# A change to a kernel

A Trainium2 kernel in raw Bass. Each change is traced through the code before it is run; then its result is given, and at the end why.

## The inputs

From the reference program:

~~~python
kernel_name = 'mk_vit_tower_postln_d2_tok_img1024_r4_d89858'
~~~

The reference program's inputs, by name, type and shape:

~~~text
x: float32 [16, 96, 96, 3]
L0_tok_W_proj: float32 [256, 768]
L0_tok_b_proj: float32 [256]
L0_tok_pos_emb: float32 [36, 256]
L0_attn_Wk: float32 [256, 256]
L0_attn_Wq: float32 [256, 256]
L0_attn_Wv: float32 [256, 256]
L0_attn_Wu: float32 [256, 256]
L0_attn_kln_w: float32 [16]
L0_attn_kln_b: float32 [16]
L0_attn_qln_w: float32 [16]
L0_attn_qln_b: float32 [16]
L0_ffn_cn_w1: float32 [256, 256]
L0_ffn_cn_b1: float32 [256]
L0_ffn_cn_w2: float32 [256, 128]
L0_ffn_cn_b2: float32 [128]
L0_ffn_cn_w3: float32 [128, 64]
L0_ffn_cn_b3: float32 [64]
L0_ffn_cn_w4: float32 [64, 1]
L0_ffn_cn_b4: float32 [1]
L0_ffn_gc_w1: float32 [256, 128]
L0_ffn_gc_b1: float32 [128]
L0_ffn_gc_w2: float32 [128, 64]
L0_ffn_gc_b2: float32 [64]
L0_ffn_gc_w3: float32 [64, 1]
L0_ffn_gc_b3: float32 [1]
L0_ffn_adaptive_range: float32 [1]
L1_attn_Wq: float32 [256, 256]
L1_attn_bq: float32 [256]
L1_attn_Wk: float32 [256, 256]
L1_attn_bk: float32 [256]
L1_attn_Wv: float32 [256, 256]
L1_attn_bv: float32 [256]
L1_attn_Wo: float32 [256, 256]
L1_attn_bo: float32 [256]
L1_ffn_Wr: float32 [256, 64]
L1_ffn_br: float32 [64]
L1_ffn_Wup: float32 [64, 256, 64]
L1_ffn_bup: float32 [64, 64]
L1_ffn_Wgate: float32 [64, 256, 64]
L1_ffn_bgate: float32 [64, 64]
L1_ffn_Wdown: float32 [64, 64, 256]
L1_ffn_bdown: float32 [64, 256]
~~~

## The kernel

This version passes the check below. Parts that the changes do not touch are left out, as marked.

~~~python
from contextlib import ExitStack
import numpy as np
import concourse.bass as bass
from concourse import mybir
F32 = mybir.dt.float32
F32R = mybir.dt.float32r
ALU = mybir.AluOpType
ACT = mybir.ActivationFunctionType
AX = mybir.AxisListType
P = 128
B, SEQ, E = 16, 36, 256
NT = B * SEQ
HALF = NT // 2
EC = E // P
# ... lines 15 to 20 left out
PAIRS = B // 2
# ... lines 22 to 32 left out
CYCLES = 3
# ... lines 34 to 74 left out
    half = HD // 2
# ... lines 76 to 87 left out
def build(nc, d, out):
    ctx = ExitStack()
    with ctx:
# ... lines 91 to 94 left out
        ps = ctx.enter_context(nc.psum_tensor("ps", [P, 8, 512], F32))
# ... lines 96 to 114 left out
        ha = sb("ha", [P, EC, NT])
        hb = sb("hb", [P, EC, NT])
        res = sb("res", [P, EC, NT])
        xc = sb("xc", [P, EC, NT])
# ... lines 119 to 132 left out
        sq = part(tmp, 0, EC, NT)
        sd = part(tmp, EC * NT, EC, NT)
        rs = part(tmp, 2 * EC * NT, EC, NT)
# ... lines 136 to 147 left out
        cx = sb("cx", [P, EC, NT])
# ... lines 149 to 153 left out
        gsum = sb("gsum", [P, EC, B])
        gg1 = sb("gg1", [P, B])
        gg2 = sb("gg2", [64, B])
        gth = sb("gth", [P, B])
        gco = sb("gco", [P, 2])
# ... lines 159 to 198 left out
        before = xc[:].rearrange("p c n -> p (c n)")[:, 0:2 * NT - NX]
# ... lines 200 to 208 left out
        def C(name, rows=P):
            a, n = CST[name]
            return cst[0:rows, a:a + n]
        def par_col(name, rows=P):
            return par[0:rows, PCOL[name]:PCOL[name] + 1]
# ... lines 214 to 220 left out
        s_ld_gc = sem("s_ld_gc")
# ... lines 222 to 254 left out
        s_s_read = sem("s_s_read")
        s_sub_ready = sem("s_sub_ready")
# ... lines 257 to 264 left out
        s_u_psum = sem("s_u_psum")
        s_r_ready = sem("s_r_ready")
        s_mean_psum = sem("s_mean_psum")
        s_xc_ready = sem("s_xc_ready")
        s_sqn_ready = sem("s_sqn_ready")
        s_var_psum = sem("s_var_psum")
        s_sdn_ready = sem("s_sdn_ready")
        s_x_ready = sem("s_x_ready")
        s_pool_ready = sem("s_pool_ready")
        s_gsum_ready = sem("s_gsum_ready")
        s_g1p = sem("s_g1p")
        s_g1r = sem("s_g1r")
        s_g2p = sem("s_g2p")
        s_g2r = sem("s_g2r")
        s_g3p = sem("s_g3p")
        s_g3r = sem("s_g3r")
        s_l1p = sem("s_l1p")
        s_l1r = sem("s_l1r")
# ... lines 283 to 288 left out
        s_f_ready = sem("s_f_ready")
# ... lines 290 to 333 left out
        def hs_(half):
            return slice(half * HALF, (half + 1) * HALF)
        def split(ap):
            return ap.rearrange("p (b t) -> p b t", t=SEQ)
        @block.sync
        def _(sp):
            sp.dma_start(cst[:], d["cst"]).then_inc(s_ld_cst, 16)
            sp.dma_start(par[:], d["par"]).then_inc(s_ld_par, 16)
            sp.dma_start(wa0[:, 0:2], d["wa0"][:, 0:2]).then_inc(s_ld_a0k, 16)
            for i in range(3):
                sp.dma_start(w_proj[:, 2 * i:2 * i + 2], d["w_proj"][:, 2 * i:2 * i + 2]).then_inc(s_ld_x[i], 16)
                sp.dma_start(patches[:, 2 * i:2 * i + 2], d["patches"][:, 2 * i:2 * i + 2]).then_inc(s_ld_x[i], 16)
            sp.dma_start(posb[:], d["pos"]).then_inc(s_ld_pos, 16)
            sp.dma_start(wa0[:, 2:4], d["wa0"][:, 2:4]).then_inc(s_ld_a0v, 16)
            sp.dma_start(cw[:], d["cw"]).then_inc(s_ld_cn, 16)
            sp.dma_start(gw[:], d["gw"]).then_inc(s_ld_gc, 16)
            sp.dma_start(wr[:], d["wr"]).then_inc(s_ld_wr, 16)
            sp.dma_start(br[:], d["br"]).then_inc(s_ld_wr, 16)
            sp.dma_start(bdown[:], d["bdown"]).then_inc(s_ld_misc, 16)
            sp.dma_start(bup[:], d["bup"]).then_inc(s_ld_misc, 16)
# ... lines 354 to 360 stand in the diff
                sp.dma_start(fs_dram[:, hs_(half)], fst[NX * half:NX * half + NX, :]).then_inc(s_fs_stored, 16)
            sp.wait_ge(s_fs_stored, 32)
            fs_rows = fs_dram.rearrange("(p j) n -> j p n", j=2)
            for f in range(XP // FP):
                if f >= FB:
                    sp.wait_ge(s_hw_ready, FP * (f - FB + 1))
                for j in range(2):
                    sp.dma_start(fb[XH * j:XH * j + XH, f % FB],
                                 fs_rows[j:j + 1, FP * f:FP * f + FP, :].to_broadcast([XH, FP, NT]))\
                      .then_inc(s_fb_ld[f % FB], 16)
            for i in range(TTN):
                sp.wait_ge(s_out_ready, i + 1)
                sp.dma_start(out[i * TT:(i + 1) * TT, :], ofin[:, i, :]).then_inc(s_stored, 16)
            sp.wait_ge(s_stored, 16 * TTN)
# ... lines 375 to 378 left out
        gw1 = gw[:, 0:2 * P].rearrange("p (c n) -> p c n", c=EC)
        gw2 = gw[:, 2 * P:2 * P + 64]
        gw3 = gw[0:64, 2 * P + 64:2 * P + 64 + P]
        def layer_in(layer):
            return ha if layer == 0 else hb
        def pass_io(cy):
            return [(hb, res), (res, xc), (xc, res)][cy]
        @block.tensor
        def _(pe):
            def proj(w, x, bank, half_first=True):
                for half in range(2):
                    for c in range(EC):
                        for k in range(EC):
                            ins = pe.matmul(ps[:, bank + 2 * c + half, 0:HALF], w[:, k, c * P:(c + 1) * P],
                                            x[:, k, hs_(half)], start=(k == 0), stop=(k == EC - 1))
                return ins
            pe.wait_ge(s_ld_cst, 16)
            pe.wait_ge(s_ld_a0k, 16)
            for m in range(2):
                for ci in range(EC):
                    for co_ in range(EC):
                        ins = pe.matmul(ps[:, 4 + m, ci * E + co_ * P:ci * E + co_ * P + P],
                                        wa0[:, m, co_, ci * P:(ci + 1) * P], C("center"), start=True, stop=True)
                ins.then_inc(s_w_psum, 1)
            for k in range(KD):
                if k % 2 == 0:
                    pe.wait_ge(s_ld_x[k // 2], 32)
                for half in range(2):
                    for c in range(EC):
# ... lines 408 to 426 stand in the diff
                def back(m):
                    pe.wait_ge(s_hrs_ready, m + 1)
                    for t in (0, 2, 1, 3):
                        if t == 1:
                            pe.wait_ge(s_back_first, 2 * m + 2)
                        for c in range(EC):
                            ins = pe.matmul(ps[:, 4 * m + 2 * (t // 2) + c, (t % 2) * QT:(t % 2 + 1) * QT],
                                            C("head_back")[32 * t:32 * t + 32, c * P:(c + 1) * P],
                                            hrs[32 * t:32 * t + 32, m], start=True, stop=True)
                        ins.then_inc(s_back_psum if t % 2 else s_back_first, 1)
                if layer == 0:
                    pe.wait_ge(s_w_ready, 2)
                    pe.wait_ge(s_h0_ready, 4)
                    proj(wkc[:, 0], x, 0).then_inc(s_kraw, 1)
                    proj(wkc[:, 1], x, 4).then_inc(s_qraw, 1)
                    for m, (psum, squares) in enumerate(((s_kvar, s_sq_k), (s_qvar, s_sq_q))):
                        pe.wait_ge(squares, 1)
                        pe.wait_ge(s_kcopy, m + 1)
                        buf = sq if m == 0 else sd
                        for t in range(4):
                            for c in range(EC):
                                ins = pe.matmul(ps[32 * t:32 * t + 32, 4 * m, 0:QT],
                                                C("head_rows")[:, 32 * c:32 * c + 32], buf[:, c, t * QT:(t + 1) * QT],
# ... lines 450 to 454 left out
                else:
                    pe.wait_ge(s_ld_a1, 16)
                    for half in range(2):
                        pe.wait_ge(s_x_ready, 3 + half)
# ... lines 459 to 466 left out
                def scores(n, i):
                    if i >= 2:
                        pe.wait_ge(s_s_read if layer == 0 else s_sub_ready, n - 1)
                    for j in range(2):
                        b = 2 * i + j
                        for c in range(EC):
                            ins = pe.matmul(ps[QP * j:QP * j + QP, 2 * (i % 2) + c, 0:HPC * SEQ],
                                            qt[:, c, b * SEQ:b * SEQ + QP], kb[:, c, :, b * SEQ:(b + 1) * SEQ],
                                            start=True, stop=True)
                    ins.then_inc(s_s_psum, 1)
                def values(n, i):
                    if i == 0:
                        pe.wait_ge(s_qhat_ready if layer == 0 else s_qb_ready, 2 + 2 * layer)
                    if n:
                        pe.wait_ge(s_vm_ready, n)
                    for j in range(2):
                        pe.wait_ge(s_xr_ready, 2 * n + j + 1)
                        for k in range(EC):
                            ins = pe.matmul(ps[0:TRI * SEQ, 6, j * E:(j + 1) * E], xr[:, j, k, :], w[:, 2, k, :],
                                            start=(k == 0), stop=(k == EC - 1))
                    ins.then_inc(s_v_psum, 1)
                def turn(i):
                    n = n0 + i
                    if n:
                        pe.wait_ge(s_turned, n + layer)
                    if i < PAIRS:
                        pe.wait_ge(s_p_ready, n + 1)
                        for t in range(NTRI):
                            ins = pe.transpose(ps[0:TRI * SEQ, 4 + t // 3, (t % 3) * P:(t % 3 + 1) * P],
# ... lines 496 to 501 left out
                def weigh(n):
                    pe.wait_ge(s_turned, n + layer + 1)
                    pe.wait_ge(s_vm_ready, n + 1)
                    if n:
                        pe.wait_ge(s_o_ready, n)
                    for j in range(2):
                        for t in range(NTRI):
                            a, b_ = TRI * HD * t, min(TRI * HD * (t + 1), E)
# ... lines 510 to 515 stand in the diff
                for i in range(PAIRS + 2):
                    if i == PAIRS // 2 - 1:
                        pe.wait_ge(s_q_ready, 2 * layer + 2)
                    if i == PAIRS // 2:
                        pe.wait_ge(s_kb2_ready, layer + 1)
                    if i < PAIRS:
                        scores(n0 + i, i)
                    if i >= 1:
# ... lines 524 to 546 stand in the diff
                    u = 2 * cy + half
                    if cy == 0:
# ... lines 549 to 565 stand in the diff
                      .then_inc(s_l3p, 1)
                for half in range(2):
# ... lines 568 to 576 stand in the diff
                    pe.wait_ge(s_sc_ready, 1)
                    for i in range(TTN // 2):
                        ins = pe.transpose(ps[:, 3, i * TT:(i + 1) * TT],
                                           sc[:, i, :, :].rearrange("p h e -> p (h e)"), ident[0:TT, 0:TT])
                    ins.then_inc(s_tr_psum, 1)
                elif step == "shift":
                    pe.wait_ge(s_srt_ready, 1)
                    pe.matmul(ps[0:NX, 2, 0:HALF], ident[:, NX:P], srt[:], start=True, stop=True).then_inc(s_sh_psum, 1)
                elif step == "sums":
                    pe.wait_ge(s_st_ready, 1)
                    pe.matmul(ps[:, 1, 0:2 * NG], both, st[:], start=True, stop=True).then_inc(s_st_psum, 1)
                elif step == "groups":
                    pe.wait_ge(s_dg_ready, 1)
                    for j, bank in enumerate((0, 2)):
                        pe.matmul(ps[:, bank, 0:HALF], C("ones", NX),
                                  dg[:].rearrange("p g e -> p (g e)")[:, hs_(j)], start=True, stop=True)\
                          .then_inc(s_g_psum, 1)
                elif step == "selected":
                    pe.wait_ge(s_d_ready, 2)
                    pe.matmul(ps[:, 1, 0:NG], C("same_expert"), sel[:], start=True, stop=True).then_inc(s_d_psum, 1)
                elif step == "counts":
                    pe.wait_ge(s_cnt_ready, nk)
                    pe.matmul(ps[0:NX, 2, 0:nk], C("same_expert")[:, 0:NX], cnt[:, 0:nk], start=True, stop=True)
                    pe.matmul(ps[NX:P, 2, 0:nk], C("same_expert")[:, NX:P], cnt[:, 0:nk], start=True, stop=False)
                    pe.matmul(ps[NX:P, 2, 0:nk], ident[0:NX, 0:NX], cnt[0:NX, nk:2 * nk], start=False, stop=True)\
                      .then_inc(s_cnt_psum, 1)
                elif step == "total":
                    pe.wait_ge(s_mk_ready, 1)
                    pe.matmul(ps[:, 3, 0:HALF], C("same_half"), msc[:], start=True, stop=True).then_inc(s_sum_psum, 1)
            pe.wait_ge(s_ld_wr, 32)
            pe.wait_ge(s_x_ready, 6)
            for i in range(TTN):
                for k in range(EC):
                    ins = pe.matmul(ps[0:TT, 3, i * NX:(i + 1) * NX], ha[:, k, i * TT:(i + 1) * TT], wr[:, k, :],
# ... lines 611 to 652 left out
            ins.then_inc(s_y_psum, 1)
            pe.wait_ge(s_y_ready, 1)
            for i in range(TTN):
                for c in range(EC):
                    ins = pe.transpose(ps[0:TT, 4 + i // 2, (i % 2) * E + c * P:(i % 2) * E + (c + 1) * P],
                                       res[:, c, i * TT:(i + 1) * TT], ident)
                if i % 2:
                    ins.then_inc(s_yt_psum, 1)
        @block.scalar
# ... lines 662 to 667 stand in the diff
                act.activation(wkc[:, m].rearrange("p c n -> p (c n)"), ps[:, 4 + m, :], ACT.Copy)\
                   .then_inc(s_w_ready, 1)
            def bank4(first, half=None):
# ... lines 671 to 684 stand in the diff
                        for c in range(EC):
                            if layer == 0:
                                ins = act.activation(kb[:, c, h, hs_(half)], kc[:, c, hs_(half)], ACT.Identity,
                                                     bias=scal[:, 1, h:h + 1], scale=scal[:, 0, h:h + 1])
                            else:
                                ins = act.activation(kb[:, c, h, hs_(half)], kc[:, c, hs_(half)], ACT.Copy,
                                                     scale=C("head_of")[:, h:h + 1])
                    return ins
                if layer == 0:
                    act.wait_ge(s_kcopy, 1)
                    act.activation(sq, kc[:], ACT.Square).then_inc(s_sq_k, 1)
                    act.wait_ge(s_kcopy, 2)
                    act.activation(sd, cx[:], ACT.Square).then_inc(s_sq_q, 1)
                    for m, psum in enumerate((s_kvar, s_qvar)):
                        act.wait_ge(psum, 1)
                        act.activation(hsd[:, m], ps[:, 4 * m, 0:QT], ACT.Sqrt, bias=C("eps")).then_inc(s_hsd_ready, 1)
# ... lines 701 to 703 left out
                    for half in range(2):
                        act.wait_ge(s_qhat_ready, half + 1)
                        act.activation(qt[:, :, hs_(half)], cx[:, :, hs_(half)], ACT.Identity, bias=par_col("qln_b"),
                                       scale=par_col("qln_w")).then_inc(s_q_ready, 1)
                else:
                    for half in range(2):
                        for m, (psum, bias, buf) in enumerate(((s_k1_psum, "bk", kc), (s_q1_psum, "bq", cx))):
                            act.wait_ge(psum, half + 1)
                            for c in range(EC):
                                ins = act.activation(buf[:, c, hs_(half)], ps[:, 4 * m + 2 * c + half, 0:HALF],
                                                     ACT.Identity, bias=par_col(bias + ("1" if c else "")))
# ... lines 715 to 717 left out
                n0 = PAIRS * layer
                def exps(n):
                    act.wait_ge(s_sub_ready, n + 1)
                    if n >= 2:
                        act.wait_ge(s_turn_psum, n - 1 + layer)
                        act.wait_ge(s_rs_done, n - 1)
                    act.activation(psb[:, n % 2, 0:HEADS, :], ssb[:, n % 2], ACT.Exp, scale=0.25)\
                       .then_inc(s_p_ready, 1)
                def keep_turned(i):
                    n = n0 + i
                    act.wait_ge(s_turn_psum, n + layer + 1)
                    if i < PAIRS:
                        if n >= 2:
                            act.wait_ge(s_o_psum, n - 1)
                        ins = act.activation(pt[:, n % 2].rearrange("p (a t) q -> p a (t q)", a=2),
                                             ps[0:TRI * SEQ, 4:6, 0:3 * P], ACT.Copy)
                    if i >= 1:
                        for c in range(EC):
                            dst = cx[:, c, 2 * (i - 1) * SEQ:2 * i * SEQ].rearrange("p (j t) -> p j t", j=2)
                            src = ps[:, 4 + c, 3 * P:4 * P].rearrange("p (j q) -> p j q", j=2)[:, :, 0:SEQ]
                            if layer == 0:
                                ins = act.activation(dst, src, ACT.Copy)
                            else:
                                ins = act.activation(dst, src, ACT.Identity, bias=par_col("bv1" if c else "bv"))
                    ins.then_inc(s_turned, 1)
                for i in range(PAIRS + 2):
                    if i >= 1:
                        keep_turned(i - 1)
                    if i < PAIRS:
                        exps(n0 + i)
                    if i == 0:
                        act.wait_ge(s_khat_ready, 2 * layer + 2)
                    if i < 3:
# ... lines 751 to 766 stand in the diff
                    for c in range(EC):
# ... lines 768 to 777 stand in the diff
                                   bias=par_col("cn_b3", 64)).then_inc(s_l3r, 1)
                for half in range(2):
# ... lines 780 to 788 stand in the diff
                if u >= WS:
                    if u - WS < WU:
                        act.wait_ge(s_ug_psum, u - WS + 1)
                    else:
                        act.wait_ge(s_y_psum, u - WS - WU + 1)
                w_ = w_in[:, u].rearrange("p c n -> p (c n)") if u < WU else wdown[:, u - WU]
                act.activation(w_parts[:, u % WS, 0], w_, ACT.Copy).then_inc(s_whi_ready, 1)
            act.wait_ge(s_ld_in, 16)
# ... lines 797 to 808 left out
            for u in range(WU):
# ... lines 810 to 818 left out
                if u % 2 == 0:
                    act.activation(uu[:, p % 2].rearrange("p (h n) -> p h n", h=2), ps[:, bank:bank + 2, 0:HALF],
                                   ACT.Silu, bias=bup[:, p:p + 1]).then_inc(s_ug_ready, 1)
                else:
                    act.activation(vv[:, p % 2].rearrange("p (h n) -> p h n", h=2), ps[:, bank:bank + 2, 0:HALF],
                                   ACT.Identity, bias=bgate[:, p:p + 1]).then_inc(s_ug_ready, 1)
            for p in range(XP):
                if p >= HEAD:
# ... lines 827 to 832 stand in the diff
        def _(pool):
            for j in range(2):
                pool.memset(psb[:, j, HEADS:NTRI * TRI, :], 0.0).then_inc(s_pool_n, 1)
            for layer in range(2):
                x = layer_in(layer)
                if layer == 0:
                    pool.wait_ge(s_h0_ready, 4)
                else:
                    pool.wait_ge(s_x_ready, 4)
                for i in range(PAIRS):
                    if layer and i == 1:
                        def blocks(x):
                            return x[:, :, hs_(1)].rearrange("p c (b t) -> p c b t", t=SEQ)
                        cosb = C("cos").unsqueeze(1).unsqueeze(1).to_broadcast([P, EC, B // 2, SEQ])
                        sinb = C("sin").unsqueeze(1).unsqueeze(1).to_broadcast([P, EC, B // 2, SEQ])
                        pool.wait_ge(s_qswap_ready, 1)
                        pool.tensor_tensor(blocks(ha), blocks(ha), sinb, ALU.mult).then_inc(s_rope_n, 1)
                        pool.tensor_tensor(blocks(cx), blocks(cx), cosb, ALU.mult).then_inc(s_rope_n, 1)
                        pool.wait_ge(s_rope_n, 2)
                        pool.tensor_tensor(qt[:, :, hs_(1)], cx[:, :, hs_(1)], ha[:, :, hs_(1)], ALU.add)\
                            .then_inc(s_q_ready, 1)
                    if layer or i:
                        pool.wait_ge(s_v_psum, PAIRS * layer + i)
                    for j in range(2):
                        b = 2 * i + j
                        rep = x[:, :, b * SEQ:(b + 1) * SEQ].unsqueeze(2).to_broadcast([P, EC, TRI, SEQ])
                        pool.tensor_copy(xr[:, j].rearrange("p k (r t) -> p k r t", r=TRI), rep).then_inc(s_xr_ready, 1)
            pool.wait_ge(s_ld_cst, 16)
            pool.wait_ge(s_x_ready, 6)
            pool.memset(sel[:], 0.0).then_inc(s_pool_n, 1)
            for i, (rows, first) in enumerate(((slice(0, NX), 0), (slice(NX, P), NG - NGH))):
# ... lines 864 to 866 left out
                pool.tensor_copy(before[rows, at:at + NX], C("before")[rows, :]).then_inc(s_pool_n, 1)
                pool.memset(before[rows, at + NX:2 * NT - NX], 0.0).then_inc(s_pool_n, 1)
            pool.wait_ge(s_pool_n, 9)
            def split_weights(u):
                pool.wait_ge(s_whi_ready, u + 1)
                w_ = w_in[:, u].rearrange("p c n -> p (c n)") if u < WU else wdown[:, u - WU]
                pool.tensor_tensor(w_parts[:, u % WS, 1], w_, w_parts[:, u % WS, 0].bitcast(F32), ALU.subtract)\
# ... lines 874 to 876 left out
            for u in range(WU):
                split_weights(u + AHEAD)
                if u % 2:
                    p = u // 2
                    pool.wait_ge(s_ug_ready, u + 1)
                    pool.tensor_tensor(hh[:, p], uu[:, p % 2], vv[:, p % 2], ALU.mult).then_inc(s_hh_ready, 1)
# ... lines 883 to 885 left out
        def _(v):
# ... lines 887 to 890 left out
            def chain(ins):
                mark(ins)
                v.wait_ge(s_dve_n, marked[0])
# ... lines 894 to 897 left out
            chain(v.tensor_scalar(gco[:, 0:1], par_col("cn_b4"), 0.5, None, ALU.mult))
            v.tensor_scalar(gco[:, 1:2], par_col("gc_b3"), 0.5, None, ALU.mult).then_inc(s_pool_ready, 1)
            for c in range(EC):
                mark(v.tensor_scalar(posb[:, c], posb[:, c], par_col("b_proj1" if c else "b_proj"), None, ALU.add))
            v.wait_ge(s_dve_n, marked[0])
            v.wait_ge(s_tok_psum, 1)
            for c in range(EC):
                for half in range(2):
                    v.tensor_tensor(split(ha[:, c, hs_(half)]), split(ps[:, 2 * c + half, 0:HALF]),
                                    posb[:, c].unsqueeze(1).to_broadcast([P, B // 2, SEQ]), ALU.add)\
# ... lines 908 to 928 stand in the diff
                        ins = v.tensor_scalar(scal[:, j], C("head_of"), par_col(col), None, ALU.mult)
                    ins.then_inc(s_scal_ready, 1)
                    v.wait_ge(s_kraw, 1)
                    for c in range(EC):
                        for half in range(2):
                            ins = v.tensor_copy(kc[:, c, hs_(half)], ps[:, 2 * c + half, 0:HALF])
                    ins.then_inc(s_kcopy, 1)
                    v.wait_ge(s_qraw, 1)
                    for c in range(EC):
                        for half in range(2):
                            ins = v.tensor_copy(cx[:, c, hs_(half)], ps[:, 4 + 2 * c + half, 0:HALF])
                    ins.then_inc(s_kcopy, 1)
                    v.wait_ge(s_kcopy, 2)
                    for m in range(2):
                        v.wait_ge(s_hsd_ready, m + 1)
                        v.reciprocal(hrs[:, m], hsd[:, m]).then_inc(s_hrs_ready, 1)
                    for m, (x_, done) in enumerate(((kc, s_khat_ready), (cx, s_qhat_ready))):
                        for half in range(2):
                            v.wait_ge(s_back_psum, 2 * m + half + 1)
                            v.tensor_tensor(x_[:, :, hs_(half)], x_[:, :, hs_(half)],
                                            ps[:, 4 * m + 2 * half:4 * m + 2 * half + 2, 0:HALF], ALU.mult).then_inc(done, 1)
                        if m == 0:
                            v.wait_ge(s_scal_ready, 1)
                            v.wait_ge(s_khat_ready, 1)
                            for h in range(DVE_HEADS):
                                for c in range(EC):
                                    ins = v.tensor_scalar(kb[:, c, h, hs_(0)], kc[:, c, hs_(0)], scal[:, 0, h:h + 1],
                                                          scal[:, 1, h:h + 1], ALU.mult, ALU.add)
                            ins.then_inc(s_kb_ready, 1)
                else:
                    cosb = C("cos").unsqueeze(1).unsqueeze(1).to_broadcast([P, EC, B // 2, SEQ])
                    sinb = C("sin").unsqueeze(1).unsqueeze(1).to_broadcast([P, EC, B // 2, SEQ])
                    def blocks(x, half):
                        return x[:, :, hs_(half)].rearrange("p c (b t) -> p c b t", t=SEQ)
                    for half in range(2):
                        v.wait_ge(s_qb_ready, 2 * half + 1)
                        mark(v.stream_shuffle(xc[:, :, hs_(half)], kc[:, :, hs_(half)], SHUFFLE))
                        v.wait_ge(s_qb_ready, 2 * half + 2)
                        shuffled = v.stream_shuffle(ha[:, :, hs_(half)], cx[:, :, hs_(half)], SHUFFLE)
# ... lines 968 to 984 left out
                        if half == 0:
# ... lines 986 to 989 left out
                            for h in range(DVE_HEADS):
                                for c in range(EC):
                                    ins = v.tensor_scalar(kb[:, c, h, hs_(0)], kc[:, c, hs_(0)],
                                                          C("head_of")[:, h:h + 1], None, ALU.mult)
                            ins.then_inc(s_kb_ready, 1)
                n0 = PAIRS * layer
                def spread(a):
                    return a.unsqueeze(2).to_broadcast([P, HEADS, SEQ])
                def keep_values(n):
# ... lines 999 to 1001 left out
                    v.tensor_tensor(vm[:, n % 2], ps[0:TRI * SEQ, 6, :].rearrange("p (j e) -> p j e", j=2),
                                    C("v_mask", TRI * SEQ).unsqueeze(1).to_broadcast([TRI * SEQ, 2, E]), ALU.mult)\
                     .then_inc(s_vm_ready, 1)
                def shift(n, i):
                    a = n % 2
                    pss = ps[:, 2 * a:2 * a + 2, 0:HPC * SEQ].rearrange("p c (h t) -> p c h t", t=SEQ)
# ... lines 1008 to 1011 left out
                    if layer == 0:
                        causal = C("causal").unsqueeze(1).unsqueeze(1).to_broadcast([P, EC, HPC, SEQ])
                        v.tensor_tensor(sh, pss, causal, ALU.add).then_inc(s_s_read, 1)
                        v.wait_ge(s_s_read, n + 1)
                        chain(v.tensor_reduce(mx[:, a], ssb[:, a], AX.X, ALU.max))
                        v.tensor_tensor(ssb[:, a], ssb[:, a], spread(mx[:, a]), ALU.subtract).then_inc(s_sub_ready, 1)
                    else:
                        mv = mx[:, a].rearrange("p (c h) -> p c h", c=EC)
                        chain(v.tensor_reduce(mv, pss, AX.X, ALU.max))
                        v.tensor_tensor(sh, pss, mv.unsqueeze(3).to_broadcast([P, EC, HPC, SEQ]), ALU.subtract)\
                         .then_inc(s_sub_ready, 1)
                def sums(n):
                    a = n % 2
                    v.wait_ge(s_p_ready, n + 1)
                    v.tensor_reduce(sm[:, a], psb[:, a, 0:HEADS, :], AX.X, ALU.add).then_inc(s_rs_done, 1)
                    v.wait_ge(s_rs_done, n + 1)
                    chain(v.reciprocal(rc[:, a], sm[:, a]))
                def keep_weighed(n):
                    a = n % 2
                    v.wait_ge(s_o_psum, n + 1)
                    if n >= 2:
                        v.wait_ge(s_turn_psum, n + layer)
                    v.tensor_tensor(osb[:, a].rearrange("p (h d) -> p h d", d=HD),
# ... lines 1035 to 1040 stand in the diff
                    if i >= 1:
# ... lines 1042 to 1063 stand in the diff
            ins.then_inc(s_gsum_ready, 1)
            v.wait_ge(s_g3r, 1)
            chain(v.tensor_scalar(cg[:], gth[:], par_col("ar"), 0.7, ALU.mult, ALU.mult))
            mark(v.tensor_scalar(cg[:], cg[:], 0.1, None, ALU.add))
            chain(v.tensor_scalar(scal[:, 0, 0:1], par_col("ar"), 0.3, None, ALU.mult))
            for cy in range(CYCLES):
                xin, xout = pass_io(cy)
                for half in range(2):
                    u = 2 * cy + half
                    t_ = hs_(half)
                    v.wait_ge(s_th_ready, u + 1)
                    if cy > 0:
                        v.wait_ge(s_f_ready, u - 1)
                    cgb = cg[:, half * B // 2:(half + 1) * B // 2].unsqueeze(2).to_broadcast([P, B // 2, SEQ])
                    chain(v.scalar_tensor_tensor(split(co[:, t_]), split(th[:, t_]), scal[:, 0, 0:1], cgb,
                                                 ALU.mult, ALU.add))
                    mark(v.scalar_tensor_tensor(g1[:, 0, t_], xin[:, 1, t_], C("sign"), co[:, t_], ALU.mult, ALU.mult))
# ... lines 1081 to 1093 stand in the diff
            v.wait_ge(s_ld_wr, 32)
            chain(v.tensor_tensor(lg[:], ps[0:TT, 3, 0:TTN * NX].rearrange("p (i e) -> p i e", e=NX),
                                  br[:].unsqueeze(1).to_broadcast([TT, TTN, NX]), ALU.add))
            chain(v.tensor_reduce(lm[:], lg[:], AX.X, ALU.max))
            v.tensor_tensor(lg[:], lg[:], lm[:].unsqueeze(2).to_broadcast([TT, TTN, NX]), ALU.subtract)\
             .then_inc(s_lg_sub, 1)
            v.wait_ge(s_lg_exp, 1)
            chain(v.tensor_reduce(ls[:].rearrange("p (i h) -> p i h", h=2), sc[:], AX.X, ALU.add))
            chain(v.reciprocal(lr[:], ls[:]))
            flat = sc[:].rearrange("p i h e -> p (i h) e")
            v.tensor_tensor(flat, flat, lr[:].unsqueeze(2).to_broadcast([TT, TTN, NX]), ALU.mult)\
# ... lines 1105 to 1124 left out
            chain(v.tensor_tensor(srt[:, 0:near], srt[:, 0:near], srt[:, far:HALF], ALU.min))
            src, dst = srt, alt
            for m in (128, 64, 32, 16, 8, 4, 2, 1):
                n = far if m >= near else HALF
                a = src[:, 0:n].rearrange("p (n two m) -> p n two m", two=2, m=m)
                b_ = dst[:, 0:n].rearrange("p (n two m) -> p n two m", two=2, m=m)
# ... lines 1131 to 1138 left out
                src, dst = dst, src
# ... lines 1140 to 1148 left out
            src, dst = ma, mb
            for m in (256, 128, 64):
# ... lines 1151 to 1154 left out
                src, dst = dst, src
# ... lines 1156 to 1160 left out
            v.tensor_tensor(dg[:], ident[0:NX, 0:NX].unsqueeze(1).to_broadcast([NX, NG, NX]),
                            st[:, 0:NG].unsqueeze(2).to_broadcast([NX, NG, NX]), ALU.mult).then_inc(s_dg_ready, 1)
# ... lines 1163 to 1170 left out
            for g in range(NGH):
                v.tensor_scalar(junk[:].rearrange("p (j n) -> p j n", j=2), gall, st3[:, g:g + 1], None,
                                ALU.is_gt, ALU.add, accum_out=rank[:, g:g + 1]).then_inc(s_rank_ready, 1)
# ... lines 1174 to 1215 left out
            v.tensor_tensor(msc[:], mask[:], se[:], ALU.mult).then_inc(s_mk_ready, 1)
# ... lines 1217 to 1220 left out
            v.tensor_tensor(fst[:], msc[:], rden[:], ALU.mult).then_inc(s_fs_ready, 1)
            for p in range(XP + LAG):
                if p < XP:
# ... lines 1224 to 1227 left out
                    v.tensor_tensor(hw[p % 3], hh[:, p], fb[:, p // FP % FB, p % FP], ALU.mult).then_inc(s_hw_ready, 1)
# ... lines 1229 to 1242 left out
            v.wait_ge(s_sdn_ready, 7)
            chain(v.reciprocal(rsf[:], sdf[:]))
            for i in range(TTN):
                v.tensor_scalar(ofin[:, i], ps[0:TT, 4 + i // 2, (i % 2) * E:(i % 2 + 1) * E], ag[:, i, 0:1],
                                rsf[:, i:i + 1], ALU.subtract, ALU.mult).then_inc(s_out_ready, 1)
def _layout(a):
# ... lines 1249 to 1251 left out
    cols = {
# ... lines 1253 to 1256 left out
        "gc_b2": a["L0_ffn_gc_b2"], "gc_b3": np.tile(a["L0_ffn_gc_b3"], P), "ar": np.tile(a["L0_ffn_adaptive_range"], P),
# ... lines 1258 to 1296 left out
~~~

## The check

Each version is built for the chip and then run in the instruction-level simulator with its race detector on. The run must end, and the outputs must be finite and agree with the reference within bounds. A version can fail by a data race, a semaphore race, a deadlock, NaN or inf, wrong values, a read of memory that it has not written, or a refusal by the build. The simulator fills memory that was never written with NaN and refuses most reads of bytes that still belong to an earlier tile. The race detector takes semaphore waits and drains, with what follows from them, as order. Queue order serves between TensorE's matmuls and transposes, except in the row-tile case below; on another engine it does not order a compute instruction's write after an earlier compute instruction's read, whatever the distance. It also counts as data races, when nothing orders them, two engines on one PSUM bank and 32-partition quadrant, reads included; two matmuls from different row tiles of one tiling mode into one bank and quadrant; and two Pool instructions in which different Q7 cores both read or both write the same 16 partitions, the cores being counted from each operand's start partition. A wait on an engine's compute instruction covers its earlier compute instructions. Most reads of SBUF or PSUM bytes last written under another tensor's name are refused, padding included.

## Change 1, to the kernel above

~~~diff
--- before.py
+++ after.py
@@ -354,7 +354,7 @@
             sp.dma_start(bgate[:], d["bgate"]).then_inc(s_ld_misc, 16)
             sp.dma_start(into[:, 4 * EC * E:], d["w_in"]).then_inc(s_ld_in, 16)
             sp.dma_start(wdown[:], d["wdown"]).then_inc(s_ld_down, 16)
-            sp.wait_ge(s_u_psum, 1)
+            sp.wait_ge(s_u_psum, 2)
             sp.dma_start(wa1[:], d["wa1"]).then_inc(s_ld_a1, 16)
             sp.wait_ge(s_fs_ready, 1)
             for half in range(2):
@@ -408,19 +408,18 @@
                         ins = pe.matmul(ps[:, 2 * c + half, 0:HALF], w_proj[:, k, c * P:(c + 1) * P],
                                         patches[:, k, hs_(half)], start=(k == 0), stop=(k == KD - 1))
             ins.then_inc(s_tok_psum, 1)
-            def norm_stats(n):
-                for half in range(2):
-                    pe.wait_ge(s_r_ready, 2 * n + half + 1)
-                    for c in range(EC):
-                        ins = pe.matmul(ps[:, 4 + half, 0:HALF], C("all_mean"), res[:, c, hs_(half)],
-                                        start=(c == 0), stop=(c == EC - 1))
-                    ins.then_inc(s_mean_psum, 1)
-                for half in range(2):
-                    pe.wait_ge(s_sqn_ready, 2 * n + half + 1)
-                    for c in range(EC):
-                        ins = pe.matmul(ps[:, 6 + half, 0:HALF], C("all_mean"), sq[:, c, hs_(half)],
-                                        start=(c == 0), stop=(c == EC - 1))
-                    ins.then_inc(s_var_psum, 1)
+            def mean(n, half):
+                pe.wait_ge(s_r_ready, 2 * n + half + 1)
+                for c in range(EC):
+                    ins = pe.matmul(ps[:, 6 + half, 0:HALF], C("all_mean"), res[:, c, hs_(half)],
+                                    start=(c == 0), stop=(c == EC - 1))
+                ins.then_inc(s_mean_psum, 1)
+            def variance(n, half):
+                pe.wait_ge(s_sqn_ready, 2 * n + half + 1)
+                for c in range(EC):
+                    ins = pe.matmul(ps[:, 3 * half, 0:HALF], C("all_mean"), sq[:, c, hs_(half)],
+                                    start=(c == 0), stop=(c == EC - 1))
+                ins.then_inc(s_var_psum, 1)
             def attention(layer):
                 x = layer_in(layer)
                 w = wa0 if layer == 0 else wa1
@@ -510,6 +509,12 @@
                             ins = pe.matmul(ps[QP * j:QP * j + QP, 7, a:b_], pt[:, n % 2, t, QP * j:QP * j + QP],
                                             vm[:, n % 2, j, a:b_], start=True, stop=True)
                     ins.then_inc(s_o_psum, 1)
+                def project_out(half):
+                    for c in range(EC):
+                        for k in range(EC):
+                            ins = pe.matmul(ps[:, 2 * half + c, 0:HALF], w[:, 3, k, c * P:(c + 1) * P],
+                                            cx[:, k, hs_(half)], start=(k == 0), stop=(k == EC - 1))
+                    ins.then_inc(s_u_psum, 1)
                 n0 = PAIRS * layer
                 pe.wait_ge(s_kb_ready, 2 * layer + 2)
                 pe.wait_ge(s_q_ready, 2 * layer + 1)
@@ -524,23 +529,35 @@
                         turn(i - 1)
                     if i < PAIRS:
                         values(n0 + i, i)
+                    if i == PAIRS:
+                        pe.wait_ge(s_s_read if layer == 0 else s_sub_ready, n0 + PAIRS - 1)
+                        project_out(0)
                     if 1 <= i <= PAIRS:
                         weigh(n0 + i - 1)
+                    if i == PAIRS:
+                        mean(2 * layer, 0)
                 pe.wait_ge(s_turned, (PAIRS + 1) * (layer + 1))
-                proj(w[:, 3], cx, 0).then_inc(s_u_psum, 1)
+                project_out(1)
+                variance(2 * layer, 0)
+                mean(2 * layer, 1)
+                variance(2 * layer, 1)
             attention(0)
-            norm_stats(0)
-            pe.wait_ge(s_ld_gc, 16)
-            pe.wait_ge(s_gsum_ready, 1)
-            for k in range(EC):
-                ins = pe.matmul(ps[:, 3, 320:320 + B], gw1[:, k, :], gsum[:, k, :], start=(k == 0), stop=(k == EC - 1))
-            ins.then_inc(s_g1p, 1)
-            pe.wait_ge(s_g1r, 1)
-            pe.matmul(ps[0:64, 3, 336:336 + B], gw2, gg1[:], start=True, stop=True).then_inc(s_g2p, 1)
-            pe.wait_ge(s_g2r, 1)
-            pe.matmul(ps[:, 3, 352:352 + B], gw3, gg2[:], start=True, stop=True).then_inc(s_g3p, 1)
+            def global_net(layer):
+                if layer == 1:
+                    pe.wait_ge(s_ld_gc, 16)
+                    pe.wait_ge(s_gsum_ready, 1)
+                    pe.wait_ge(s_l1r, 1)
+                    for k in range(EC):
+                        ins = pe.matmul(ps[:, 1, 320:320 + B], gw1[:, k, :], gsum[:, k, :],
+                                        start=(k == 0), stop=(k == EC - 1))
+                    ins.then_inc(s_g1p, 1)
+                elif layer == 2:
+                    pe.wait_ge(s_g1r, 1)
+                    pe.matmul(ps[0:64, 1, 336:336 + B], gw2, gg1[:], start=True, stop=True).then_inc(s_g2p, 1)
+                else:
+                    pe.wait_ge(s_g2r, 1)
+                    pe.matmul(ps[:, 1, 352:352 + B], gw3, gg2[:], start=True, stop=True).then_inc(s_g3p, 1)
             pe.wait_ge(s_ld_cn, 16)
-            pe.wait_ge(s_g3r, 1)
             for cy in range(CYCLES):
                 xin, _ = pass_io(cy)
                 for half in range(2):
@@ -549,17 +566,22 @@
                         pe.wait_ge(s_x_ready, half + 1)
                     else:
                         pe.wait_ge(s_f_ready, u - 1)
+                        pe.wait_ge(s_g3r, 1)
                     for c in range(EC):
                         for k in range(EC):
                             ins = pe.matmul(ps[:, 4 * half + c, 0:HALF], cw1[:, k, c * P:(c + 1) * P],
                                             xin[:, k, hs_(half)], start=(k == 0), stop=(k == EC - 1))
                     ins.then_inc(s_l1p, 1)
+                if cy == 0:
+                    global_net(1)
                 for half in range(2):
                     pe.wait_ge(s_l1r, 2 * cy + half + 1)
                     for k in range(EC):
                         ins = pe.matmul(ps[:, 4 * half + 2, 0:HALF], cw2[:, k, :], g1[:, k, hs_(half)],
                                         start=(k == 0), stop=(k == EC - 1))
                     ins.then_inc(s_l2p, 1)
+                    if cy == 0:
+                        global_net(2 + half)
                 for half in range(2):
                     pe.wait_ge(s_l2r, 2 * cy + half + 1)
                     pe.matmul(ps[0:64, 4 * half + 3, 0:HALF], cw3, g2[:, hs_(half)], start=True, stop=True)\
@@ -568,9 +590,11 @@
                     pe.wait_ge(s_l3r, 2 * cy + half + 1)
                     pe.matmul(ps[:, 4 * half, 0:HALF], cw4, g3[:, hs_(half)], start=True, stop=True)\
                       .then_inc(s_l4p, 1)
-            norm_stats(1)
+            for half in range(2):
+                mean(1, half)
+            for half in range(2):
+                variance(1, half)
             attention(1)
-            norm_stats(2)
             both = C("same_expert", NX)
             def route(step):
                 if step == "scores":
@@ -662,6 +686,7 @@
         def _(act):
             act.wait_ge(s_ld_par, 16)
             act.wait_ge(s_ld_cst, 16)
+            act.preload_act_table(ACT.Sqrt)
             act.memzero(qt[:, :, NT:NT + QP]).then_inc(s_act_n, 1)
             for m in range(2):
                 act.wait_ge(s_w_psum, m + 1)
@@ -671,14 +696,13 @@
                 return ps[:, first:first + 4, 0:HALF].rearrange("p (c h) n -> p c h n", c=EC)
             def halves(x):
                 return x[:, :, 0:NT].rearrange("p c (h n) -> p c h n", h=2)
-            def norm(n):
-                for half in range(2):
-                    act.wait_ge(s_xc_ready, 2 * n + half + 1)
-                    act.activation(sq[:, :, hs_(half)], xc[:, :, hs_(half)], ACT.Square).then_inc(s_sqn_ready, 1)
-                for half in range(2):
-                    act.wait_ge(s_var_psum, 2 * n + half + 1)
-                    act.activation(sd[:, 0, hs_(half)], ps[:, 6 + half, 0:HALF], ACT.Sqrt, bias=C("eps"))\
-                       .then_inc(s_sdn_ready, 1)
+            def square(n, half):
+                act.wait_ge(s_xc_ready, 2 * n + half + 1)
+                act.activation(sq[:, :, hs_(half)], xc[:, :, hs_(half)], ACT.Square).then_inc(s_sqn_ready, 1)
+            def deviation(n, half):
+                act.wait_ge(s_var_psum, 2 * n + half + 1)
+                act.activation(sd[:, 0, hs_(half)], ps[:, 3 * half, 0:HALF], ACT.Sqrt, bias=C("eps"))\
+                   .then_inc(s_sdn_ready, 1)
             def attention(layer):
                 def spread_keys(half, first, last):
                     for h in range(first, last):
@@ -751,16 +775,25 @@
                         ins = spread_keys(1, 3 * i, min(3 * i + 3, HPC))
                         if i == 2:
                             ins.then_inc(s_kb2_ready, 1)
+                act.preload_act_table(ACT.Sqrt)
+                for half in range(2):
+                    square(2 * layer, half)
+                    deviation(2 * layer, half)
             attention(0)
-            norm(0)
-            act.wait_ge(s_g1p, 1)
-            act.activation(gg1[:], ps[:, 3, 320:320 + B], ACT.Gelu, bias=par_col("gc_b1"), scale=1.0 / SEQ)\
-               .then_inc(s_g1r, 1)
-            act.wait_ge(s_g2p, 1)
-            act.activation(gg2[:], ps[0:64, 3, 336:336 + B], ACT.Gelu, bias=par_col("gc_b2", 64)).then_inc(s_g2r, 1)
-            act.wait_ge(s_g3p, 1)
-            act.wait_ge(s_pool_ready, 1)
-            act.activation(gth[:], ps[:, 3, 352:352 + B], ACT.Tanh, bias=gco[:, 1:2], scale=0.5).then_inc(s_g3r, 1)
+            def global_net(layer):
+                if layer == 1:
+                    act.wait_ge(s_g1p, 1)
+                    act.activation(gg1[:], ps[:, 1, 320:320 + B], ACT.Gelu, bias=par_col("gc_b1"), scale=1.0 / SEQ)\
+                       .then_inc(s_g1r, 1)
+                elif layer == 2:
+                    act.wait_ge(s_g2p, 1)
+                    act.activation(gg2[:], ps[0:64, 1, 336:336 + B], ACT.Gelu, bias=par_col("gc_b2", 64))\
+                       .then_inc(s_g2r, 1)
+                else:
+                    act.wait_ge(s_g3p, 1)
+                    act.wait_ge(s_pool_ready, 1)
+                    act.activation(gth[:], ps[:, 1, 352:352 + B], ACT.Tanh, bias=gco[:, 1:2], scale=0.5)\
+                       .then_inc(s_g3r, 1)
             for cy in range(CYCLES):
                 for half in range(2):
                     act.wait_ge(s_l1p, 2 * cy + half + 1)
@@ -768,10 +801,14 @@
                         ins = act.activation(g1[:, c, hs_(half)], ps[:, 4 * half + c, 0:HALF], ACT.Gelu,
                                              bias=par_col("cn_b11" if c else "cn_b1"))
                     ins.then_inc(s_l1r, 1)
+                if cy == 0:
+                    global_net(1)
                 for half in range(2):
                     act.wait_ge(s_l2p, 2 * cy + half + 1)
                     act.activation(g2[:, hs_(half)], ps[:, 4 * half + 2, 0:HALF], ACT.Gelu, bias=par_col("cn_b2"))\
                        .then_inc(s_l2r, 1)
+                    if cy == 0:
+                        global_net(2 + half)
                 for half in range(2):
                     act.wait_ge(s_l3p, 2 * cy + half + 1)
                     act.activation(g3[:, hs_(half)], ps[0:64, 4 * half + 3, 0:HALF], ACT.Gelu,
@@ -780,9 +817,12 @@
                     act.wait_ge(s_l4p, 2 * cy + half + 1)
                     act.activation(th[:, hs_(half)], ps[:, 4 * half, 0:HALF], ACT.Tanh, bias=gco[:, 0:1], scale=0.5)\
                        .then_inc(s_th_ready, 1)
-            norm(1)
+            act.preload_act_table(ACT.Sqrt)
+            for half in range(2):
+                square(1, half)
+            for half in range(2):
+                deviation(1, half)
             attention(1)
-            norm(2)
             act.wait_ge(s_x_ready, 6)
             act.activation(x_hi, ha[:], ACT.Copy).then_inc(s_xhi_ready, 1)
             def split_weights(u):
@@ -827,6 +867,7 @@
                     split_hidden(p)
                 if AHEAD <= p + 1 < XP:
                     split_weights(WU + p + 1)
+            act.preload_act_table(ACT.Sqrt)
             act.wait_ge(s_ag_ready, TTN)
             act.activation(sdf[:], ag[:, :, 1], ACT.Sqrt, bias=C("eps", TT)).then_inc(s_sdn_ready, 1)
         @block.gpsimd
@@ -908,21 +949,19 @@
                      .then_inc(s_h0_ready, 1)
             def halves(x):
                 return x[:, :, 0:NT].rearrange("p c (h n) -> p c h n", h=2)
-            def norm(n, dst):
-                for half in range(2):
-                    v.wait_ge(s_mean_psum, 2 * n + half + 1)
-                    v.wait_ge(s_r_ready, 2 * n + half + 1)
-                    v.tensor_tensor(xc[:, :, hs_(half)], res[:, :, hs_(half)],
-                                    ps[:, 4 + half, 0:HALF].unsqueeze(1).to_broadcast([P, EC, HALF]), ALU.subtract)\
-                     .then_inc(s_xc_ready, 1)
-                for half in range(2):
-                    v.wait_ge(s_sdn_ready, 2 * n + half + 1)
-                    chain(v.reciprocal(rs[:, 0, hs_(half)], sd[:, 0, hs_(half)]))
-                    if half == 0:
-                        v.wait_ge(s_xc_ready, 2 * n + 2)
-                    v.tensor_tensor(dst[:, :, hs_(half)], xc[:, :, hs_(half)],
-                                    rs[:, 0, hs_(half)].unsqueeze(1).to_broadcast([P, EC, HALF]), ALU.mult)\
-                     .then_inc(s_x_ready, 1)
+            def center(n, half):
+                v.wait_ge(s_mean_psum, 2 * n + half + 1)
+                v.wait_ge(s_r_ready, 2 * n + half + 1)
+                v.tensor_tensor(xc[:, :, hs_(half)], res[:, :, hs_(half)],
+                                ps[:, 6 + half, 0:HALF].unsqueeze(1).to_broadcast([P, EC, HALF]), ALU.subtract)\
+                 .then_inc(s_xc_ready, 1)
+            def rescale(n, half, dst):
+                v.wait_ge(s_sdn_ready, 2 * n + half + 1)
+                chain(v.reciprocal(rs[:, 0, hs_(half)], sd[:, 0, hs_(half)]))
+                v.wait_ge(s_xc_ready, 2 * n + half + 1)
+                v.tensor_tensor(dst[:, :, hs_(half)], xc[:, :, hs_(half)],
+                                rs[:, 0, hs_(half)].unsqueeze(1).to_broadcast([P, EC, HALF]), ALU.mult)\
+                 .then_inc(s_x_ready, 1)
             def attention(layer):
                 if layer == 0:
                     for j, col in enumerate(("kln_w", "kln_b")):
@@ -1035,6 +1074,18 @@
                                     ps[:, 7, 0:E].rearrange("p (h d) -> p h d", d=HD),
                                     rc[:, a].unsqueeze(2).to_broadcast([P, HEADS, HD]), ALU.mult)\
                      .then_inc(s_o_ready, 1)
+                def residual(half):
+                    x = layer_in(layer)
+                    v.wait_ge(s_u_psum, 2 * layer + half + 1)
+                    for c in range(EC):
+                        if layer == 0:
+                            ins = v.tensor_tensor(res[:, c, hs_(half)], ps[:, 2 * half + c, 0:HALF], x[:, c, hs_(half)],
+                                                  ALU.add)
+                        else:
+                            ins = v.scalar_tensor_tensor(res[:, c, hs_(half)], ps[:, 2 * half + c, 0:HALF],
+                                                         par_col("bo1" if c else "bo"), x[:, c, hs_(half)],
+                                                         ALU.add, ALU.add)
+                    ins.then_inc(s_r_ready, 1)
                 for i in range(PAIRS + 1):
                     if i < PAIRS:
                         shift(n0 + i, i)
@@ -1042,22 +1093,16 @@
                         sums(n0 + i - 1)
                     if i < PAIRS:
                         keep_values(n0 + i)
+                    if i == PAIRS:
+                        residual(0)
                     if i >= 1:
                         keep_weighed(n0 + i - 1)
-                v.wait_ge(s_u_psum, layer + 1)
-                x = layer_in(layer)
-                for half in range(2):
-                    for c in range(EC):
-                        if layer == 0:
-                            ins = v.tensor_tensor(res[:, c, hs_(half)], ps[:, 2 * c + half, 0:HALF], x[:, c, hs_(half)],
-                                                  ALU.add)
-                        else:
-                            ins = v.scalar_tensor_tensor(res[:, c, hs_(half)], ps[:, 2 * c + half, 0:HALF],
-                                                         par_col("bo1" if c else "bo"), x[:, c, hs_(half)],
-                                                         ALU.add, ALU.add)
-                    ins.then_inc(s_r_ready, 1)
+                center(2 * layer, 0)
+                residual(1)
+                center(2 * layer, 1)
+                for half in range(2):
+                    rescale(2 * layer, half, hb if layer == 0 else ha)
             attention(0)
-            norm(0, hb)
             v.wait_ge(s_x_ready, 2)
             for c in range(EC):
                 ins = v.tensor_reduce(gsum[:, c], split(hb[:, c, :]), AX.X, ALU.add)
@@ -1081,13 +1126,14 @@
                     chain(v.scalar_tensor_tensor(g1[:, 1, t_], xin[:, 0, t_], C("minus_sign"), co[:, t_], ALU.mult, ALU.mult))
                     ins = v.tensor_tensor(xout[:, :, t_], xin[:, :, t_], g1[:, :, t_], ALU.add)
                     ins.then_inc(s_f_ready, 1)
+                    if cy == CYCLES - 1:
+                        v.wait_ge(s_f_ready, u + 1)
+                        v.tensor_tensor(res[:, :, t_], res[:, :, t_], hb[:, :, t_], ALU.add).then_inc(s_r_ready, 1)
             for half in range(2):
-                v.wait_ge(s_f_ready, 2 * CYCLES - 1 + half)
-                v.tensor_tensor(res[:, :, hs_(half)], res[:, :, hs_(half)], hb[:, :, hs_(half)], ALU.add)\
-                 .then_inc(s_r_ready, 1)
-            norm(1, hb)
+                center(1, half)
+            for half in range(2):
+                rescale(1, half, hb)
             attention(1)
-            norm(2, ha)
             v.wait_ge(s_xhi_ready, 1)
             v.tensor_tensor(x_lo, ha[:], x_hi.bitcast(F32), ALU.subtract).then_inc(s_xlo_ready, 1)
             v.wait_ge(s_lg_psum, 1)
~~~

### Trace

1. Hunks in order.
- SP: the `wa1` load waits `s_u_psum` 2, not 1.
- PE: `norm_stats` becomes `mean` (banks 6, 7) and `variance` (banks 0, 3).
- PE: new `project_out(half)`, banks `2*half+c`, one `s_u_psum` per half.
- PE loop: `project_out(0)` and `mean(2*layer, 0)` at i = 8; the rest after the loop. `global_net` uses bank 1, cycle 0. New `s_g3r` wait for cy > 0.
- ACT: `norm` becomes `square`/`deviation`; `preload_act_table` added; gate activations moved into cycle 0.
- DVE: `center`, `rescale`, `residual`; the last-cycle `res + hb` moves into the loop.

2. Counts. `s_u_psum` gains 2 per layer; `residual` waits `2*layer+half+1`, giving 1, 2, 3, 4. `s_r_ready`: layer 0 gives 1, 2, the cycles 3, 4, layer 1 gives 5, 6; `mean(n, half)` waits `2*n+half+1`, which matches for n = 0, 1, 2. `s_xc_ready`, `s_sqn_ready`, `s_var_psum` and `s_x_ready` each reach 6, and `s_sdn_ready` reaches 6 before the final `wait_ge(s_sdn_ready, 7)`. The `wa1` load still follows the last read of `wa0` by layer 0, since increment 2 is on `project_out(1)`.

3. Is cx half 0 complete when `project_out(0)` reads it? HALF = 288 = 8 batches, so pairs 0 to 3. At i = 8 PE has just run `turn(7)`, which waits `s_turned, n + layer`: 7 in layer 0, 15+1 = 16 in layer 1 (9 from layer 0 plus 7). That means `keep_turned(6)` has finished, and it writes pair 5. ACT's later writes go to pairs 6 and 7, in half 1. The read is complete and disjoint.

4. Are banks 0, 1 free for it? Scores i = 6 uses `2*(i % 2)+c` = 0, 1, and i = 7 uses 2, 3. The added wait is `n0 + PAIRS - 1` = 7 (or 15) on `s_s_read` (or `s_sub_ready`), the increment of the last PSUM read in `shift` for i = 6. Free. For `project_out(1)` in banks 2, 3, PE first waits `s_turned` 9 (18); the chain runs back through `exps(7)`, which waits `s_sub_ready` 8 (16), after `shift(7)` read them.

5. Bank 6 for `mean(.,0)`: last written by `values(7)`, read by `keep_values(7)`. `weigh(7)`, just in front, waits `s_vm_ready, n + 1`; that closes it. Bank 7 for `mean(.,1)`: written by `weigh(7)`, read by `keep_weighed(7)`. `mean(.,1)` waits the second `s_r_ready`, on `residual(1)`, which DVE issues after `keep_weighed(7)`; a wait on a compute instruction covers earlier compute instructions of that engine.

6. Bank 0 for `variance(.,0)`: `residual(0)` reads it. The path is `residual(0)`, `center(0)` with `s_xc_ready`, `square` with `s_sqn_ready`, then the PE wait. Bank 3 for `variance(.,1)` has the same chain through `residual(1)` and `center(1)`. The other engines are then on other banks: DVE in `residual(1)` on 2, 3 while PE writes 0, and ACT in `deviation(0)` on 0 while PE writes 7. The Trainium skill states that pairs on different banks run clean.

7. Could the new order deadlock? DVE at i = 8: `sums(7)` needs `s_p_ready` 8, then `residual(0)` needs `s_u_psum`, then `keep_weighed(7)` needs `s_o_psum` 8. PE at i = 8: `turn(7)`, `project_out(0)`, `weigh(7)` (needs `s_o_ready` 7, given by DVE at its i = 7), then `mean` on `s_r_ready`. PE signals what DVE needs before it waits for DVE. At i = 9 `turn(8)` needs the last weighed pair, which comes after `residual(0)`. Afterwards PE runs projection, variance 0, mean 1, variance 1; ACT square 0, deviation 0, square 1, deviation 1; DVE center 0, residual 1, center 1, rescales. Variance 0 needs only center 0, mean 1 only residual 1. No cycle.

8. Do the earlier norm writes hit live tmp bytes? The lines for what shares tmp are left out. ACT starts `square` only after `keep_turned(8)`, which waits `s_turn_psum` for turn 8, after every score, value and weighting matmul. PE reads outstanding after it are `project_out(1)` on `w` and `cx`, and the new norm matmuls. The printed lines show no overlap.

9. After the norms. Layer 0: l1 half 0 writes banks 0, 1 after `s_x_ready` 1, so `deviation(0)` has read bank 0; l3 half 0 writes bank 3 after `s_x_ready` 2, so `deviation(1)` has read it. Into `attention(1)`, half 0 starts at `s_x_ready` 3 while `deviation(1)` may still read bank 3. ACT reads the half-0 results from `4*m+2*c+half` = 0, 2, 4, 6, so bank 3 belongs to half 1, behind `s_x_ready` 4. Router logits in bank 3 wait `s_x_ready` 6.

10. Gate network in bank 1, columns 320 to 368. It shares the bank with l1 half 0, c = 1, whose ACT read carries `s_l1r` 1; `global_net(1)` waits it. Steps 2 and 3 wait `s_g1r` and `s_g2r`, so the previous ACT read is over; ACT waits `s_g1p`, `s_g2p`, `s_g3p`. Each group is finished before the next start flag clears the bank's bits. In between, l2 uses banks 2 and 6. Cycle 1 rewrites bank 1 only after the added `s_g3r`. DVE waits `s_g3r` before its first cycle, and nothing on that path needs DVE beyond `s_gsum_ready`, so cycle 0's l1 to l2 proceeds.

11. Last cycle: `wait_ge(s_f_ready, u + 1)` is 5, 6, then `res + hb` raises `s_r_ready` to 3, 4. `center(1, half)` overwrites xc, whose cycle-2 DVE readers precede `s_f_ready` 5 and 6, both waited. PE's xc reads precede `s_th_ready`. `rescale` writes hb after `center` waited `s_r_ready` 3 and 4, covering the adds that read hb. `mean(1, 0)` into bank 6 follows `s_th_ready` 5, after ACT read both l2 and l3 halves. Banks 0 and 3 are free likewise.

12. `rescale` waits `s_xc_ready` `2*n+half+1`, its chained reciprocal and `s_sdn_ready`. The rs rewrite at the next norm follows waits depending on `s_x_ready`. Later `before` writes into xc wait `s_x_ready` 6.

13. `preload_act_table(ACT.Sqrt)`: no operand and no memory. The Trainium skill describes the table load as an ACT instruction but does not say how the builder names it; it should not alter values.

14. No fault found. The riskiest access is `mean(2*layer, 0)` overwriting bank 6 inside the pair loop, closed by `pe.wait_ge(s_vm_ready, n + 1)` in `weigh`. What remains is unseen aliasing and the builder call. The forecast is a pass.

Verdict before the run: it passes the check (chance of passing: 85 in 100).

### Result

The version passed the check.

## Why change 1 passed

A near version failed with a data race:

~~~text
PsumBankConflict: PSUM bank conflict (core 0): PE WRITE(ps) and the earlier Activation READ(ps) both use PSUM bank 2, partitions 0-31, and nothing orders them: the earlier instruction is Activation instruction #104 and engine PE is only synchronized with Activation instructions through #103.
Prior Instruction I-2727 : ACT Activation wait:S[s_var_psum]>=4 out=[dt.float32@tmp_set+1440:[[4224, 128], [1, 288]]] in=[dt.float32@ps_set+1024:[[4096, 128], [1, 288]], dt.float32@cst_set+1390:[[1527, 128], [1, 1]], 1, 0] func=ActivationFunctionType.Sqrt  update:S[s_sdn_ready]++1
[cut]
~~~

From that version to this one:

~~~diff
--- before.py
+++ after.py
@@ -418,5 +418,5 @@
                 pe.wait_ge(s_sqn_ready, 2 * n + half + 1)
                 for c in range(EC):
-                    ins = pe.matmul(ps[:, 2 * half, 0:HALF], C("all_mean"), sq[:, c, hs_(half)],
+                    ins = pe.matmul(ps[:, 3 * half, 0:HALF], C("all_mean"), sq[:, c, hs_(half)],
                                     start=(c == 0), stop=(c == EC - 1))
                 ins.then_inc(s_var_psum, 1)
@@ -702,5 +702,5 @@
             def deviation(n, half):
                 act.wait_ge(s_var_psum, 2 * n + half + 1)
-                act.activation(sd[:, 0, hs_(half)], ps[:, 2 * half, 0:HALF], ACT.Sqrt, bias=C("eps"))\
+                act.activation(sd[:, 0, hs_(half)], ps[:, 3 * half, 0:HALF], ACT.Sqrt, bias=C("eps"))\
                    .then_inc(s_sdn_ready, 1)
             def attention(layer):
~~~

The delicate place is the second half's variance after the cycles. `variance(1, 1)` writes a bank, `deviation(1, 1)` reads it on ACT, and PE goes on into `attention(1)` half by half, waiting only `pe.wait_ge(s_x_ready, 3 + half)`. Value 3 comes from `rescale(1, 0, hb)`, which waits `s_sdn_ready` 3, so it covers the first `deviation` only.

ACT's layer-1 reads, `ps[:, 4 * m + 2 * c + half, 0:HALF]`, put half 0 in banks 0, 2, 4, 6 and half 1 in 1, 3, 5, 7.

The near version used `2 * half`, bank 2 for half 1. Its message shows the Sqrt waiting `S[s_var_psum]>=4`, that is n = 1, half 1, with PE synchronized only one ACT instruction earlier (#103, against #104). The PE writer is cut; it is likely the half-0, c = 1 key projection.

`3 * half` moves that read to bank 3. Its next writers follow `s_x_ready` 4, hence `s_sdn_ready` 4, hence this read. Bank 0 serves half 0 and is covered by value 3.

The deciding rule, two engines on one PSUM bank and quadrant with nothing ordering them, is in the message and on the skill's PSUM page, which reports a real collision error. The near version on a chip: not run.

The trace in hindsight. The forecast was right. Step 9 decided it: "bank 3 belongs to half 1, behind `s_x_ready` 4" is the exact protection that the near version lacked. The PE lines of the layer-1 projections are left out, so step 9 rests on ACT's printed reads for the banks. Step 8 rested on unseen aliasing of `tmp`, and step 13 on the builder's handling of `preload_act_table`; the pass settles both for the check, not for the chip.

To carry over. When a PSUM read moves to another bank in a kernel that runs half by half, find that bank's next PE writer and check that the semaphore value it waits for covers this half's read, not only the other half's.
